# A change to a kernel

A Trainium2 kernel in raw Bass. Each change is traced through the code before it is run; then its result is given, and at the end why.

## The inputs

The reference program's inputs, by name, type and shape:

~~~text
x: float32 [12500, 96]
src: int32 [200000]
dst: int32 [200000]
edge_attr_17: float32 [200000, 17]
edge_attr_32: float32 [200000, 32]
L0_gnn_We: float32 [32, 96]
L0_gnn_be: float32 [96]
L0_gnn_W1: float32 [96, 96]
L0_gnn_b1: float32 [96]
L0_gnn_W2: float32 [96, 96]
L0_gnn_b2: float32 [96]
L0_gnn_gamma: float32 [96]
L0_gnn_beta: float32 [96]
L1_gnn_W1: float32 [96, 17]
L1_gnn_b1: float32 [96]
L1_gnn_W2: float32 [96, 96]
L1_gnn_b2: float32 [96]
L1_gnn_Ws: float32 [96, 96]
L1_gnn_bs: float32 [96]
L1_gnn_Wn: float32 [96, 96]
L1_gnn_bn: float32 [96]
~~~

## The kernel

This version passes the check below. Parts that the changes do not touch are left out, as marked.

~~~python
import concourse.bass as bass
from concourse import mybir
from contextlib import ExitStack
def gnn_two_layers_kernel(
    nc: bass.Bass,
    x: bass.AP,
    src: bass.AP,
    dst: bass.AP,
    edge_attr_17: bass.AP,
    edge_attr_32: bass.AP,
    We: bass.AP,
    be: bass.AP,
    W1: bass.AP,
    b1: bass.AP,
    W2: bass.AP,
    b2: bass.AP,
    gamma: bass.AP,
    beta: bass.AP,
    V1T: bass.AP,
    c1: bass.AP,
    V2T: bass.AP,
    c2: bass.AP,
# ... lines 23 to 27 left out
):
# ... lines 29 to 32 left out
    ALU = mybir.AluOpType
    ACT = mybir.ActivationFunctionType
    AX = mybir.AxisListType
    ds = bass.ds
    P = 128
    N, D = x.shape
    E, F0 = edge_attr_32.shape
    F1 = edge_attr_17.shape[1]
    TILES = 8
    HALF = TILES // 2
    BLOCK = P * TILES
    BLOCKS = -(-E // BLOCK)
    RING = 4
    ROUNDS = BLOCKS // RING
    assert ROUNDS * RING == BLOCKS
    WINDOW = 96
    META = 12
    SHARED = (BLOCKS * BLOCK - E) // TILES
    EPS = 1e-5
    KN = 4
    PN = 125
    CHUNK = KN * PN
    CHUNKS = N // CHUNK
    CHUNK_ROUNDS = CHUNKS // RING
    assert CHUNKS * CHUNK == N and CHUNKS == CHUNK_ROUNDS * RING + 1
    SPLIT = 112
    BLK_A = P
    BLK_B = BLOCKS - BLK_A
    ea_rows = [edge_attr_32.rearrange("(r j) f -> r (j f)", j=TILES),
               edge_attr_17.rearrange("(r j) f -> r (j f)", j=TILES)]
    EA_LAST = E // TILES - P
    x1 = nc.dram_tensor("x1_rows", (N, D), f32).ap()
    ctx = ExitStack()
    with ctx:
        def sb(name, shape, dt=f32):
            return ctx.enter_context(nc.sbuf_tensor(name, shape, dt))
        def sem(name):
            return ctx.enter_context(nc.semaphore(name))
# ... lines 71 to 86 left out
        eps_c = sb("eps_c", [P, 1])
        bias_out = sb("bias_out", [D, 1])
        scale_bn = sb("scale_bn", [D, 1])
        shift_bn = sb("shift_bn", [D, 1])
        bn_tmp = sb("bn_tmp", [D, 2])
        shared = sb("shared", [P, 4 * BLOCK])
        raw = [shared[0:nb, n * BLOCK:(n + 1) * BLOCK].bitcast(i32)
               for n, nb in enumerate((BLK_A, BLK_B, BLK_A, BLK_B))]
        at = 2 * CHUNK
        z = shared[0:D, 0:at].rearrange("d (v n) -> d v n", v=2)
        y, yn = (shared[0:PN, at + n * 2 * KN * D:at + (n + 1) * 2 * KN * D].rearrange("p (v n) -> p v n", v=2)
                 for n in range(2))
        at += 4 * KN * D
        xr = shared[0:PN, at:at + RING * KN * D].rearrange("p (v n) -> p v n", v=RING)
        rowsf = sb("rowsf", [P, 4, BLOCK])
        reach = sb("reach", [P, 2, 2])
        meta = sb("meta", [1, ROUNDS * META], i32)
        diag = sb("diag", [P, 4, P])
        lo_all = sb("lo_all", [P, BLOCKS])
        least = sb("least", [CHUNKS, 2, ROUNDS])
        chunk_end = sb("chunk_end", [CHUNKS, 1])
        passed = sb("passed", [CHUNKS, ROUNDS])
        src_all = sb("src_all", [P, (BLOCKS + RING) * TILES], i32)
# ... lines 110 to 112 left out
        idx = sb("idx", [P, RING, TILES], i32)
# ... lines 114 to 127 left out
        ck_lnmv = sb("ck_lnmv", [PN, KN, 2])
        ck_lnsd = sb("ck_lnsd", [PN, KN])
        ck_lnrs = sb("ck_lnrs", [PN, KN])
        ck_lnnb = sb("ck_lnnb", [PN, KN])
        bnst = sb("bnst", [D, CHUNKS * 6])
        bnmv = sb("bnmv", [D, 2])
        lnst = sb("lnst", [PN, 2, KN * 6])
        lnmv = sb("lnmv", [PN, 2, KN, 2])
        lnsd = sb("lnsd", [PN, 2, KN])
        lnrs = sb("lnrs", [PN, 2, KN])
        lnnb = sb("lnnb", [PN, 2, KN])
        bank = [ctx.enter_context(nc.psum_tensor(f"bank{n}", [P, 512], f32)) for n in range(8)]
        ps_eaT = bank[0]
        ps_ck = bank[1]
        ps_ck_mid = bank[7]
        ps_feat = bank[2:4]
        ps_h = bank[4:6]
        ps_agg = bank[6]
        ps_row = bank[4:6]
        idx_rows_in = [sem(f"idx_rows_in{n}") for n in range(4)]
        weights_in = sem("weights_in")
        meta_set = sem("meta_set")
        least_set = sem("least_set")
        be_split = sem("be_split")
        consts_set = sem("consts_set")
        pads_set = sem("pads_set")
# ... lines 154 to 157 left out
        idx_turned = sem("idx_turned")
        idx_taken = sem("idx_taken")
# ... lines 160 to 164 left out
        idx_ready = sem("idx_ready")
# ... lines 166 to 195 left out
        xr_in = [sem(f"xr_in{n}") for n in range(RING)]
# ... lines 197 to 199 left out
        row_made = sem("row_made")
        y_ready = sem("y_ready")
        lnst_ready = sem("lnst_ready")
        lnmv_ready = sem("lnmv_ready")
        lnsd_ready = sem("lnsd_ready")
        lnrs_ready = sem("lnrs_ready")
        lnnb_ready = sem("lnnb_ready")
        yn_ready = sem("yn_ready")
        stored = [sem(f"stored{n}") for n in range(2)]
        WEIGHT_DMAS = 3 * HALF + 4 + 2 + 7
        STORES = [32 * (CHUNKS // 2 + 1), 32 * (CHUNKS // 2)]
        IDX_GROUPS = [(n, j0) for n in range(4) for j0 in (0, HALF)]
        SHIFTS = [1 << n for n in range((ROUNDS - 1).bit_length())]
        PASSED_SET = 2 * len(SHIFTS) + 2
        META_DUE = 2 * RING
        def each_chunk(eng, body):
            for u in range(RING):
                body(u, u)
            with eng.Fori(1, CHUNK_ROUNDS) as t:
                for u in range(RING):
                    body(t * RING + u, u)
            body(CHUNKS - 1, 0)
        def first(c):
            return isinstance(c, int) and c < 2
        def chunk_reuse(eng, semaphore, c):
            if not first(c):
                eng.wait_ge(semaphore, c - 1)
        class Rounds:
            def __init__(self, eng, name, values):
                self.eng = eng
                self.table = [eng.alloc_register(f"{name}_table{n}") for n in range(values)]
                self.chunk = eng.alloc_register(f"{name}_chunk")
                self.far = eng.alloc_register(f"{name}_far")
                eng.reg_mov(self.far, 0)
            def start_layer(self):
                self.eng.reg_mov(self.chunk, 0)
            def load(self, t, at=0):
                self.eng.load(self.table, meta[0:1, ds(t * META + at, len(self.table))])
            def reach(self, u):
                return (self.eng.snap(self.table[u], min_val=0, max_val=N - 1),
                        self.eng.snap(self.table[RING + u], min_val=0, max_val=N - 1))
            def due(self):
                return self.eng.snap(self.table[-1], min_val=0, max_val=CHUNKS)
            def next_chunk(self):
                return self.eng.snap(self.chunk, min_val=0, max_val=CHUNKS)
            def due_chunk(self):
                return self.eng.snap(self.chunk, min_val=0, max_val=CHUNKS - 1)
            def chunk_done(self):
                self.eng.reg_add(self.chunk, self.chunk, 1)
            def next_far(self):
                self.eng.reg_add(self.far, self.far, 1)
                return self.eng.snap(self.far, min_val=1)
        def chunk_cols(c):
            return ds(c * CHUNK, CHUNK)
        block = ctx.enter_context(nc.Block())
        @block.sync
        def _(sp):
            def rows_of(table):
                return table.rearrange("(q k) f -> q (k f)", k=KN)
            def load_chunk(tile, table, c, semaphore):
                rows = rows_of(table)
                sp.dma_start(tile[0:SPLIT, :], rows[ds(c * PN, SPLIT), :]).then_inc(semaphore, 16)
                sp.dma_start(tile[SPLIT:PN, :], rows[ds(c * PN + SPLIT, PN - SPLIT), :]).then_inc(semaphore, 16)
            def store_chunk(table, c, tile, semaphore):
                rows = rows_of(table)
                sp.dma_start(rows[ds(c * PN, SPLIT), :], tile[0:SPLIT, :]).then_inc(semaphore, 16)
                sp.dma_start(rows[ds(c * PN + SPLIT, PN - SPLIT), :], tile[SPLIT:PN, :]).then_inc(semaphore, 16)
            full = (BLOCKS - 1 - BLK_A) // 16 * 16
            for n, (a, tA, tB) in enumerate([(src, raw[0], raw[1]), (dst, raw[2], raw[3])]):
                v = a[0:(BLOCKS - 1) * BLOCK].rearrange("(b e) -> b e", e=BLOCK)
                sp.dma_start(tA, v[0:BLK_A, :]).then_inc(idx_rows_in[2 * n], 16)
                sp.dma_start(tB[0:full, :], v[BLK_A:BLK_A + full, :]).then_inc(idx_rows_in[2 * n + 1], 16)
                sp.dma_start(tB[full:BLK_B - 1, :], v[BLK_A + full:BLOCKS - 1, :]).then_inc(idx_rows_in[2 * n + 1], 16)
                sp.dma_start(tB[BLK_B - 1:BLK_B, :],
                             a[E - BLOCK:E].rearrange("(b e) -> b e", e=BLOCK)).then_inc(idx_rows_in[2 * n + 1], 16)
            sp.wait_ge(pads_set, 2)
            for k in range(HALF):
# ... lines 277 to 289 left out
            def edges(layer, F, table):
                rounds.start_layer()
                sp.reg_mov(stores, 0)
                def load_edges(start, u, s):
                    sp.wait_ge(eaT_made, s + 1)
                    sp.dma_start(ea[:, u, 0:TILES * F], ea_rows[layer][ds(start, P), :]).then_inc(ea_in[u], 16)
                def stored_so_far():
                    return sp.snap(stores, min_val=0, max_val=CHUNKS - 1)
                def store(c):
                    sp.wait_ge(ck_yn_ready, c + 1)
                    store_chunk(out, c, ck_yn, ck_stored)
                    sp.wait_ge(ck_stored, c * 32 + 32)
                    sp.sem_inc(ck_yn_free, 1)
                    sp.reg_add(stores, stores, 1)
                def load(c):
                    sp.wait_ge(ck_out_ready, c + (layer * CHUNKS + 1))
                    load_chunk(ck_rows, table, c, ck_rows_in)
                def one_round(t):
                    for u in range(RING):
                        last = isinstance(t, int) and t == ROUNDS - 1 and u == RING - 1
                        load_edges(EA_LAST if last else t * (RING * P) + u * P, u, t * RING + (u + layer * BLOCKS))
                    if layer == 0 and isinstance(t, int) and t == 0:
                        sp.wait_ge(meta_set, 3)
                    rounds.load(t, META_DUE)
                    sp.reg_mov(loaded, rounds.chunk)
                    with sp.If(rounds.due() >= rounds.next_chunk() + 1):
                        load(rounds.due_chunk())
                        rounds.chunk_done()
                    if layer:
                        store_if_behind()
                def store_if_behind():
                    with sp.If(sp.snap(loaded, min_val=0, max_val=CHUNKS) >= sp.snap(stores, min_val=0, max_val=CHUNKS) + 1):
                        store(stored_so_far())
                one_round(0)
                with sp.Fori(1, ROUNDS - 1) as t:
                    one_round(t)
                one_round(ROUNDS - 1)
                if layer:
                    sp.reg_mov(loaded, rounds.chunk)
                    store_if_behind()
                with sp.If(rounds.next_chunk() < CHUNKS):
                    with sp.Fori(rounds.next_chunk(), CHUNKS) as c:
                        load(c)
                        if layer:
                            store(c)
            edges(0, F0, x)
            def load(c, u):
                sp.wait_ge(y_ready, c - (RING - 1))
                load_chunk(xr[:, u, :], x, c, xr_in[u])
            def store(c, u):
                sp.wait_ge(yn_ready, c + 1)
                store_chunk(x1, c, yn[:, u % 2, :], stored[u % 2])
            for c in range(RING):
                load_chunk(xr[:, c, :], x, c, xr_in[c])
            with sp.Fori(0, CHUNK_ROUNDS - 1) as t:
                for u in range(RING):
                    store(t * RING + u, u)
                    load(t * RING + (u + RING), u)
            for c in range(CHUNKS - RING - 1, CHUNKS):
                store(c, c % RING)
                if c + RING < CHUNKS:
                    load(c + RING, (c + RING) % RING)
            for v in range(2):
                sp.wait_ge(stored[v], STORES[v])
            edges(1, F1, x1)
            sp.wait_ge(ck_stored, 32 * CHUNKS)
        @block.gpsimd
        def _(pool):
            nc.gpsimd.memset(ident[:, :], 0.0).then_inc(consts_set, 1)
            pool.wait_ge(consts_set, 1)
            nc.gpsimd.affine_select(out=ident[:, :], in_=ident[:, :], compare_op=ALU.not_equal, fill=1.0,
                                    base=0, pattern=[[-1, P]], channel_multiplier=1).then_inc(consts_set, 1)
            nc.gpsimd.memset(We_diag[:, :], 0.0).then_inc(pads_set, 1)
            nc.gpsimd.memset(V1_pad[:, :, :], 0.0).then_inc(pads_set, 1)
            nc.gpsimd.iota(iota_row[:, :], pattern=[[1, WINDOW]], base=0, channel_multiplier=0,
                           allow_small_or_imprecise_dtypes=True).then_inc(consts_set, 1)
            nc.gpsimd.memset(ones[:, :], 1.0).then_inc(consts_set, 1)
            nc.gpsimd.memset(pick3[:, :], 0.0).then_inc(consts_set, 1)
            nc.gpsimd.memset(be_rows[:, :], 0.0).then_inc(consts_set, 1)
            nc.gpsimd.iota(chunk_end[:, :], pattern=[[0, 1]], base=CHUNK, channel_multiplier=CHUNK,
                           allow_small_or_imprecise_dtypes=True).then_inc(consts_set, 1)
            pool.wait_ge(consts_set, 7)
            nc.gpsimd.memset(pick3[0:3, :], 1.0).then_inc(consts_set, 1)
            pool.wait_ge(consts_set, 8)
            nc.gpsimd.memset(hT[D:D + 1, :], 1.0).then_inc(consts_set, 1)
            pool.wait_ge(consts_set, 9)
            nc.gpsimd.memset(eps_c[:, :], EPS).then_inc(consts_set, 1)
            def gather(layer, table):
                with pool.Fori(0, ROUNDS) as t:
                    for u in range(RING):
                        s = t * RING + (u + layer * BLOCKS)
                        pool.wait_ge(idx_ready, s + 1)
                        pool.wait_ge(agg_made, s + 1)
                        pool.sem_inc(pool_waited, 1)
                        for j in range(TILES):
                            nc.gpsimd.indirect_dma_start(
                                out=g[:, u, j * D:(j + 1) * D], out_offset=None, in_=table[:, :],
                                in_offset=bass.IndirectOffsetOnAxis(ap=idx[:, u, j:j + 1].bitcast(u32), axis=0),
                            ).then_inc(rows_in[u], 16)
            def normalize(c, u):
                v = u % 2
                pool.wait_ge(lnnb_ready, c + 1)
                if not first(c):
                    pool.wait_ge(stored[v], 32 * (c // 2) if isinstance(c, int) else (c - v) * 16)
                pool.sem_inc(pool_waited, 1)
                for k in range(KN):
                    last = nc.gpsimd.tensor_scalar(yn[:, v, k * D:(k + 1) * D], y[:, v, k * D:(k + 1) * D],
                                                   lnrs[:, v, k:k + 1], lnnb[:, v, k:k + 1], ALU.mult, ALU.add)
                last.then_inc(yn_ready, 1)
            gather(0, x)
            each_chunk(pool, normalize)
            for v in range(2):
                pool.wait_ge(stored[v], STORES[v])
            gather(1, x1)
        @block.tensor
        def _(pe):
            for q in (eaT_made, eaT_ready, h_made, hT_ready, feat_made, joined, msg_ready, rel_set,
                      onehot_ready, agg_made, agg_added):
                pe.sem_inc(q, RING)
# ... lines 409 to 411 left out
            for q, (n, j0) in enumerate(IDX_GROUPS):
                nb = BLK_B if n % 2 else BLK_A
                pe.wait_ge(rows_cast, n + 1)
                if q >= 6:
                    pe.wait_ge(idx_taken, q - 5)
                for k in range(HALF):
                    last = nc.tensor.transpose(bank[2 + q % 6][:, k * P:k * P + nb],
# ... lines 419 to 422 left out
            pe.wait_ge(consts_set, 10)
            pe.wait_ge(idx_taken, 3)
            for t in range(2):
                nc.tensor.matmul(bank[4][:, t * P * 2:t * P * 2 + BLK_A], ones[:, :], diag[:, 2 * t, :], start=True, stop=True)
# ... lines 427 to 432 left out
            pe.wait_ge(be_split, 9)
            pe.wait_ge(idx_taken, 9)
            pe.wait_ge(meta_set, 3)
            rounds = Rounds(pe, "pe", META_DUE + 1)
            def turn_edges(u, s, uses, F):
                pe.wait_ge(ea_in[u], uses * 16 + 16)
                pe.wait_ge(eaT_ready, s + RING)
                rows = HALF * F
                for h in range(2):
                    last = nc.tensor.transpose(ps_eaT[0:rows, h * P:(h + 1) * P],
                                               ea[:, u, h * rows:(h + 1) * rows], ident[:, :])
                last.then_inc(eaT_made, 1)
            def features0(b, u, s):
                pe.wait_ge(eaT_ready, s + (RING + 1))
                for h in range(2):
                    pe.wait_ge(joined, s * 2 + (RING + h - 1))
                    nc.tensor.matmul(ps_feat[h][:, 0:HALF * D], pick3[:, :], be_rows[:, :], start=True, stop=False)
                    nc.tensor.matmul(ps_feat[h][:, 0:HALF * D], eaT[:, u % 2, h * P:(h + 1) * P], We_diag[:, :],
                                     start=False, stop=True).then_inc(feat_made, 1)
# ... lines 452 to 468 left out
                def window(of):
                    for j in range(TILES):
                        last = nc.tensor.matmul(ps_agg[0:D, 0:WINDOW], g[:, u, j * D:(j + 1) * D], of[:, j, :],
                                                start=(j == 0), stop=(j == TILES - 1))
                    return last
# ... lines 474 to 481 left out
            def chunk_turn(layer, n):
                pe.wait_ge(ck_rows_in, n * 32 + 32)
                pe.wait_ge(ck_out_ready, n + 1)
                for k in range(KN):
                    last = nc.tensor.transpose(ps_ck[0:D, k * PN:(k + 1) * PN], ck_rows[:, k * D:(k + 1) * D],
                                               ident[0:PN, 0:PN])
                last.then_inc(ck_turned, 1)
            def chunk_first_product(layer, c, n):
                pe.wait_ge(ck_in_ready, n + 1)
                pe.wait_ge(ck_mid_ready, n + 1)
                to = ps_ck_mid[0:D, 0:CHUNK]
                if layer == 0:
                    nc.tensor.matmul(to, W1_s[:, :], ck_in[:, :], start=True, stop=True).then_inc(ck_mid_made, 1)
                else:
                    nc.tensor.matmul(to, Wn_s[:, :], aggB[:, chunk_cols(c)], start=True, stop=False)
                    nc.tensor.matmul(to, Ws_s[:, :], ck_in[:, :], start=False, stop=True).then_inc(ck_mid_made, 1)
            def chunk_last(layer, n):
                pe.wait_ge(ck_mid_ready, n + 2)
                if layer == 0:
                    nc.tensor.matmul(ps_ck[0:D, 0:CHUNK], W2_s[:, :], ck_mid[:, :], start=True, stop=True).then_inc(ck_out_made, 1)
                else:
                    for k in range(KN):
                        last = nc.tensor.transpose(ps_ck[0:PN, k * D:(k + 1) * D], ck_mid[:, k * PN:(k + 1) * PN],
                                                   ident[0:D, 0:D])
                    last.then_inc(ck_out_made, 1)
            def edges(layer, F, features, messages_ready):
                rounds.start_layer()
                turn_edges(0, layer * BLOCKS, layer * ROUNDS, F)
                features(0, 0, layer * BLOCKS)
                turn_edges(1, layer * BLOCKS + 1, layer * ROUNDS, F)
                def one_round(t):
                    rounds.load(t)
                    for u in range(RING):
                        final = isinstance(t, int)
                        s = t * RING + (u + layer * BLOCKS)
                        messages_ready(s)
                        aggregate(u, s, *rounds.reach(u))
                        if not (final and u == RING - 1):
                            features(t * RING + (u + 1), (u + 1) % RING, s + 1)
                        if not (final and u >= RING - 2):
                            turn_edges((u + 2) % RING, s + 2, t + (layer * ROUNDS + (u + 2) // RING), F)
                        if u < 3:
                            with pe.If(rounds.due() >= rounds.next_chunk() + 1):
                                c = rounds.due_chunk()
                                n = c + layer * CHUNKS
                                if u == 0:
                                    chunk_turn(layer, n)
                                if u == 1:
                                    chunk_first_product(layer, c, n)
                                if u == 2:
                                    chunk_last(layer, n)
                                    rounds.chunk_done()
                with pe.Fori(0, ROUNDS - 1) as t:
                    one_round(t)
                one_round(ROUNDS - 1)
                pe.wait_ge(agg_added, RING + (layer + 1) * BLOCKS)
                with pe.If(rounds.next_chunk() < CHUNKS):
                    with pe.Fori(rounds.next_chunk(), CHUNKS) as c:
                        n = c + layer * CHUNKS
                        chunk_turn(layer, n)
                        chunk_first_product(layer, c, n)
                        chunk_last(layer, n)
            edges(0, F0, features0, lambda s: pe.wait_ge(msg_ready, s + (RING + 1)))
            def turn_back(c, u):
                v = u % 2
                pe.wait_ge(z_ready, c + 1)
                chunk_reuse(pe, y_ready, c)
                for k in range(KN):
                    last = nc.tensor.transpose(ps_row[v][0:PN, k * D:(k + 1) * D], z[:, v, k * PN:(k + 1) * PN],
                                               ident[0:D, 0:D])
                last.then_inc(row_made, 1)
# ... lines 553 to 555 left out
        def _(act):
            def permuted(t):
                return t.rearrange("d (k p) -> d k p", k=KN)
            def by_node(t):
                return t.rearrange("d (p k) -> d k p", k=KN)
# ... lines 561 to 566 left out
            def edge_features(u, s, rows, read_by, read_count):
                act.wait_ge(eaT_made, s + (RING + 1))
                act.wait_ge(read_by, read_count)
                nc.scalar.copy(eaT[0:rows, u % 2, :], ps_eaT[0:rows, 0:2 * P]).then_inc(eaT_ready, 1)
            def hidden0(n):
                act.wait_ge(ck_mid_made, n + 2)
                act.wait_ge(ck_out_made, n + 1)
                nc.scalar.activation(ck_mid[:, :], ps_ck_mid[0:D, 0:CHUNK], ACT.Relu, bias=b1_c).then_inc(ck_mid_ready, 1)
            def input1(n):
                act.wait_ge(ck_turned, n + 1)
                act.wait_ge(ck_mid_made, n + 1)
                nc.scalar.copy(by_node(ck_in[:, :]), permuted(ps_ck[0:D, 0:CHUNK])).then_inc(ck_in_ready, 1)
            def hidden1(n):
                act.wait_ge(ck_mid_made, n + 2)
                act.wait_ge(ck_out_made, n + 1)
                nc.scalar.activation(permuted(ck_mid[:, :]), by_node(ps_ck_mid[0:D, 0:CHUNK]), ACT.Relu,
                                     bias=bias_out[:, :]).then_inc(ck_mid_ready, 1)
            def deviations1(c):
                act.wait_ge(ck_lnmv_ready, c + 1)
                nc.scalar.activation(ck_lnsd[:, :], ck_lnmv[:, :, 1], ACT.Sqrt, bias=eps_c[0:PN, :]).then_inc(ck_lnsd_ready, 1)
            def edges(layer, one_block, stages):
                rounds.start_layer()
                with act.Fori(0, ROUNDS) as t:
                    rounds.load(t, META_DUE)
                    for u in range(RING):
                        one_block(t * RING + u, u, t * RING + (u + layer * BLOCKS))
                        if u in stages:
                            with act.If(rounds.due() >= rounds.next_chunk() + 1):
                                c = rounds.due_chunk()
                                stages[u](c, c + layer * CHUNKS)
                                if u == max(stages):
                                    rounds.chunk_done()
                with act.If(rounds.next_chunk() < CHUNKS):
                    with act.Fori(rounds.next_chunk(), CHUNKS) as c:
                        for u in sorted(stages):
                            stages[u](c, c + layer * CHUNKS)
            def block0(b, u, s):
                edge_features(u, s, HALF * F0, feat_made, s * 2 + (RING - 2))
                act.wait_ge(joined, s * 2 + (RING + 2))
                nc.scalar.activation(g[:, u, :], g[:, u, :], ACT.Relu).then_inc(msg_ready, 1)
            def block1(b, u, s):
                edge_features(u, s, HALF * F1, h_made, b * 2 + (RING - 2))
                for h in range(2):
                    act.wait_ge(h_made, b * 2 + (RING + h + 1))
                    act.wait_ge(feat_made, s * 2 + (RING + h - 1))
                    nc.scalar.activation(hT[0:D, h * HALF * P:(h + 1) * HALF * P], ps_h[h][0:D, :], ACT.Relu,
                                         bias=c1_c).then_inc(hT_ready, 1)
            edges(0, block0, {2: lambda c, n: hidden0(n)})
            def normalize_roots(c, v):
                act.wait_ge(lnmv_ready, c + 1)
                nc.scalar.activation(lnsd[:, v, :], lnmv[:, v, :, 1], ACT.Sqrt, bias=eps_c[0:PN, :]).then_inc(lnsd_ready, 1)
            act.wait_ge(bn_step, 1)
            nc.scalar.activation(bn_tmp[:, 0:1], bnmv[:, 1:2], ACT.Sqrt, bias=eps_c[0:D, :]).then_inc(bn_step, 1)
            act.wait_ge(bn_step, 6)
            def batch_norm(c, u):
                v = u % 2
                chunk_reuse(act, row_made, c)
                nc.scalar.activation(permuted(z[:, v, :]), by_node(aggA[:, chunk_cols(c)]),
                                     ACT.Relu, bias=shift_bn[:, :], scale=scale_bn[:, :]).then_inc(z_ready, 1)
                if not (isinstance(c, int) and c == 0):
                    normalize_roots(c - 1, 1 - v)
            each_chunk(act, batch_norm)
            normalize_roots(CHUNKS - 1, 0)
            edges(1, block1, {1: lambda c, n: input1(n), 2: lambda c, n: hidden1(n), 3: lambda c, n: deviations1(c)})
        @block.vector
        def _(dve):
            src_v = src_all[:, :].rearrange("p (b j) -> p b j", j=TILES)
            rel_v = rel_all[:, :].rearrange("p (b j) -> p b j", j=TILES)
            for n in range(4):
                nb = BLK_B if n % 2 else BLK_A
                dve.wait_ge(idx_rows_in[n], 48 if n % 2 else 16)
                nc.vector.tensor_copy(rowsf[0:nb, n, :], raw[n]).then_inc(rows_cast, 1)
                if n == 1:
                    for q in range(4):
                        m, j0 = IDX_GROUPS[q]
                        b0, nb = (BLK_A, BLK_B) if m % 2 else (0, BLK_A)
                        dve.wait_ge(idx_turned, q + 1)
                        nc.vector.tensor_copy(src_v[:, b0:b0 + nb, j0:j0 + HALF],
                                              bank[2 + q % 6][:, :].rearrange("p (j b) -> p b j", j=HALF)[:, 0:nb, :]
                                              ).then_inc(idx_taken, 1)
                        if q == 1:
                            dve.wait_ge(idx_taken, 2)
                            for u in range(RING):
                                nc.vector.tensor_copy(idx[:, u, :], src_v[:, u, :]).then_inc(idx_ready, 1)
                    nc.vector.tensor_copy(src_v[:, BLOCKS:BLOCKS + RING, :], src_v[:, 0:RING, :]).then_inc(idx_taken, 1)
            for a, nb in ((0, BLK_A), (1, BLK_B)):
                dve.wait_ge(rows_cast, 3 + a)
                for t, op in ((0, ALU.min), (1, ALU.max)):
                    nc.vector.tensor_reduce(reach[0:nb, a, t:t + 1], rowsf[0:nb, 2 + a, :], axis=AX.X, op=op).then_inc(reach_set, 1)
            dve.wait_ge(reach_set, 4)
            dve.wait_ge(consts_set, 2)
            for t in range(2):
                for a, nb in ((0, BLK_A), (1, BLK_B)):
                    nc.vector.tensor_scalar(diag[0:nb, 2 * t + a, 0:nb], ident[0:nb, 0:nb], reach[0:nb, a, t:t + 1], None,
                                            ALU.mult).then_inc(diag_set, 1)
            dve.wait_ge(idx_turned, len(IDX_GROUPS) + 1)
            nc.vector.tensor_copy(lo_all[:, :], bank[4][:, 0:BLOCKS]).then_inc(diag_set, 1)
            meta_v = meta[:, :].rearrange("o (t m) -> o t m", m=META)
# ... lines 665 to 671 left out
            for q in range(4, 8):
                m, j0 = IDX_GROUPS[q]
                b0, nb = (BLK_A, BLK_B) if m % 2 else (0, BLK_A)
                for k in range(HALF):
                    last = nc.vector.tensor_tensor(rel_v[:, b0:b0 + nb, j0 + k], bank[2 + q % 6][:, k * P:k * P + nb],
                                                   lo_all[:, b0:b0 + nb], ALU.subtract)
                last.then_inc(idx_taken, 1)
            for n, shift in enumerate(SHIFTS):
                a, b = least[:, n % 2, :], least[:, (n + 1) % 2, :]
                dve.wait_ge(least_set, 2 * n + 1)
                nc.vector.tensor_copy(b[:, ROUNDS - shift:], a[:, ROUNDS - shift:]).then_inc(least_set, 1)
                nc.vector.tensor_tensor(b[:, 0:ROUNDS - shift], a[:, 0:ROUNDS - shift], a[:, shift:], ALU.min).then_inc(least_set, 1)
            dve.wait_ge(least_set, 2 * len(SHIFTS) + 1)
            dve.wait_ge(consts_set, 10)
            nc.vector.tensor_scalar(passed[:, :], least[:, len(SHIFTS) % 2, :], chunk_end[:, :], None,
# ... lines 687 to 709 left out
            def input0(c, n):
                dve.wait_ge(ck_turned, n + 1)
                dve.wait_ge(ck_mid_made, n + 1)
                nc.vector.tensor_tensor(ck_in[:, :].rearrange("d (p k) -> d k p", k=KN),
                                        ps_ck[0:D, 0:CHUNK].rearrange("d (k p) -> d k p", k=KN),
                                        aggA[:, chunk_cols(c)].rearrange("d (p k) -> d k p", k=KN),
                                        ALU.add).then_inc(ck_in_ready, 1)
            def result0(c, n):
                chunk = aggA[:, chunk_cols(c)]
                dve.wait_ge(ck_out_made, n + 2)
                nc.vector.tensor_scalar(chunk, ps_ck[0:D, 0:CHUNK], b2_c, None, ALU.add).then_inc(ck_out_ready, 1)
                dve.wait_ge(ck_out_ready, n + 2)
                nc.vector.bn_stats(bnst[:, ds(c * 6, 6)], chunk).then_inc(stats_ready, 1)
            def result1(c, n):
                dve.wait_ge(ck_out_made, n + 2)
                nc.vector.tensor_tensor(ck_y[:, :], ps_ck[0:PN, 0:KN * D], ck_rows[:, :], ALU.add).then_inc(ck_out_ready, 1)
                dve.wait_ge(ck_out_ready, n + 2)
                for k in range(KN):
                    last = nc.vector.bn_stats(ck_lnst[:, 6 * k:6 * k + 6], ck_y[:, k * D:(k + 1) * D])
                last.then_inc(ck_lnst_ready, 1)
                dve.wait_ge(ck_lnst_ready, c + 1)
                dve.sem_inc(dve_waited, 1)
                for k in range(KN):
                    last = nc.vector.bn_aggr(ck_lnmv[:, k, :], ck_lnst[:, 6 * k:6 * k + 6])
                last.then_inc(ck_lnmv_ready, 1)
            def normalized1(c, n):
                dve.wait_ge(ck_lnsd_ready, c + 1)
                nc.vector.reciprocal(ck_lnrs[:, :], ck_lnsd[:, :]).then_inc(ck_lnrs_ready, 1)
                dve.wait_ge(ck_lnrs_ready, c + 1)
                nc.vector.scalar_tensor_tensor(out=ck_lnnb[:, :], in0=ck_lnmv[:, :, 0], scalar=-1.0, in1=ck_lnrs[:, :],
                                               op0=ALU.mult, op1=ALU.mult).then_inc(ck_lnnb_ready, 1)
                dve.wait_ge(ck_lnnb_ready, c + 1)
                dve.wait_ge(ck_yn_free, c + 1)
                for k in range(KN):
                    last = nc.vector.tensor_scalar(ck_yn[:, k * D:(k + 1) * D], ck_y[:, k * D:(k + 1) * D],
                                                   ck_lnrs[:, k:k + 1], ck_lnnb[:, k:k + 1], ALU.mult, ALU.add)
                last.then_inc(ck_yn_ready, 1)
            def edges(layer, op, early, late):
                agg = (aggA, aggB)[layer]
                rounds.start_layer()
                def build_onehot(to, of):
                    for j in range(TILES):
                        last = nc.vector.tensor_scalar(to[:, j, :], iota_row[:, :], of[:, j:j + 1], None, ALU.is_equal)
                    return last
                def add_window(start):
                    return nc.vector.tensor_tensor(agg[:, ds(start, WINDOW)], ps_agg[0:D, 0:WINDOW],
                                                   agg[:, ds(start, WINDOW)], ALU.add)
                with dve.Fori(0, ROUNDS) as t:
                    rounds.load(t)
                    for u in range(RING):
                        b = t * RING + u
                        s = t * RING + (u + layer * BLOCKS)
                        lo, hi = rounds.reach(u)
                        nc.vector.tensor_copy(rel[:, :], rel_all[:, ds(b * TILES, TILES)]).then_inc(rel_set, 1)
                        nc.vector.tensor_copy(rel_far[:, :], rel_all[:, ds(b * TILES, TILES)]).then_inc(rel_set, 1)
                        dve.wait_ge(rel_set, s * 2 + (RING + 2))
                        build_onehot(onehot, rel).then_inc(onehot_ready, 1)
                        if u in early:
                            with dve.If(rounds.due() >= rounds.next_chunk() + 1):
                                c = rounds.due_chunk()
                                early[u](c, c + layer * CHUNKS)
                        dve.wait_ge(rows_in[u], t * (16 * TILES) + (layer * ROUNDS + 1) * (16 * TILES))
                        for h in range(2):
                            half = g[:, u, h * HALF * D:(h + 1) * HALF * D]
                            dve.wait_ge(feat_made, s * 2 + (RING + h + 1))
                            nc.vector.tensor_tensor(half, ps_feat[h][:, 0:HALF * D], half, op).then_inc(joined, 1)
                        nc.vector.tensor_copy(idx[:, u, :], src_all[:, ds((b + RING) * TILES, TILES)]).then_inc(idx_ready, 1)
                        with dve.If(hi >= lo + WINDOW):
                            with dve.Fori(lo + WINDOW, hi + 1, WINDOW) as w:
                                f = rounds.next_far()
                                nc.vector.tensor_scalar(rel_far[:, :], rel_far[:, :], -float(WINDOW), None,
                                                        ALU.add).then_inc(far_rel_set, 1)
                                dve.wait_ge(far_rel_set, f)
                                build_onehot(onehot_far, rel_far).then_inc(far_onehot, 1)
                                dve.wait_ge(far_made, f)
                                add_window(w).then_inc(far_added, 1)
                                dve.wait_ge(far_added, f)
                        dve.wait_ge(agg_made, s + (RING + 1))
                        add_window(lo).then_inc(agg_added, 1)
                        dve.wait_ge(agg_added, s + (RING + 1))
                        if u in late or u == RING - 1:
                            with dve.If(rounds.due() >= rounds.next_chunk() + 1):
                                if u in late:
                                    c = rounds.due_chunk()
                                    late[u](c, c + layer * CHUNKS)
                                if u == RING - 1:
                                    rounds.chunk_done()
                with dve.If(rounds.next_chunk() < CHUNKS):
                    with dve.Fori(rounds.next_chunk(), CHUNKS) as c:
                        for stage in (*early.values(), *late.values()):
                            stage(c, c + layer * CHUNKS)
            edges(0, ALU.add, {1: input0, 3: result0}, {})
            dve.wait_ge(stats_ready, CHUNKS)
            nc.vector.bn_aggr(bnmv[:, :], bnst[:, :]).then_inc(bn_step, 1)
            dve.wait_ge(bn_step, 2)
            nc.vector.reciprocal(bn_tmp[:, 1:2], bn_tmp[:, 0:1]).then_inc(bn_step, 1)
            dve.wait_ge(bn_step, 3)
            nc.vector.tensor_tensor(scale_bn[:, :], bn_tmp[:, 1:2], gamma_c, ALU.mult).then_inc(bn_step, 1)
            dve.wait_ge(bn_step, 4)
            nc.vector.scalar_tensor_tensor(out=shift_bn[:, :], in0=bnmv[:, 0:1], scalar=-1.0, in1=scale_bn[:, :],
                                           op0=ALU.mult, op1=ALU.mult).then_inc(bn_step, 1)
            dve.wait_ge(bn_step, 5)
            nc.vector.tensor_tensor(shift_bn[:, :], shift_bn[:, :], beta_c, ALU.add).then_inc(bn_step, 1)
            def stats(c, u):
                v = u % 2
                dve.wait_ge(row_made, c + 1)
                dve.wait_ge(xr_in[u], 32 * (c // RING + 1) if isinstance(c, int) else (c - u) * (32 // RING) + 32)
                chunk_reuse(dve, yn_ready, c)
                nc.vector.tensor_tensor(y[:, v, :], ps_row[v][0:PN, 0:KN * D], xr[:, u, :], ALU.add).then_inc(y_ready, 1)
                dve.wait_ge(y_ready, c + 1)
                for k in range(KN):
                    last = nc.vector.bn_stats(lnst[:, v, 6 * k:6 * k + 6], y[:, v, k * D:(k + 1) * D])
                last.then_inc(lnst_ready, 1)
                dve.wait_ge(lnst_ready, c + 1)
                chunk_reuse(dve, lnsd_ready, c)
                dve.sem_inc(dve_waited, 1)
                for k in range(KN):
                    last = nc.vector.bn_aggr(lnmv[:, v, k, :], lnst[:, v, 6 * k:6 * k + 6])
                last.then_inc(lnmv_ready, 1)
            def factors(c, v):
                dve.wait_ge(lnsd_ready, c + 1)
                nc.vector.reciprocal(lnrs[:, v, :], lnsd[:, v, :]).then_inc(lnrs_ready, 1)
                dve.wait_ge(lnrs_ready, c + 1)
                nc.vector.scalar_tensor_tensor(out=lnnb[:, v, :], in0=lnmv[:, v, :, 0], scalar=-1.0, in1=lnrs[:, v, :],
                                               op0=ALU.mult, op1=ALU.mult).then_inc(lnnb_ready, 1)
            def norm_chunk(c, u):
                stats(c, u)
                if not (isinstance(c, int) and c == 0):
                    factors(c - 1, 1 - u % 2)
            each_chunk(dve, norm_chunk)
            factors(CHUNKS - 1, 0)
            edges(1, ALU.mult, {3: result1}, {3: normalized1})
_INS = ['x', 'src', 'dst', 'edge_attr_17', 'edge_attr_32', 'L0_gnn_We', 'L0_gnn_be', 'L0_gnn_W1', 'L0_gnn_b1',
        'L0_gnn_W2', 'L0_gnn_b2', 'L0_gnn_gamma', 'L0_gnn_beta', 'L1_gnn_W1', 'L1_gnn_b1', 'L1_gnn_W2', 'L1_gnn_b2',
        'L1_gnn_Ws', 'L1_gnn_bs', 'L1_gnn_Wn', 'L1_gnn_bn']
_TRANSPOSED = ('L1_gnn_W1', 'L1_gnn_W2', 'L1_gnn_Ws', 'L1_gnn_Wn')
_OUTS = [((12500, 96), 'float32')]
def kernel(**inputs):
# ... lines 848 to 853 left out
    for name in _INS:
# ... lines 855 to 857 left out
        args.append(nc.dram_tensor(f"in_{name}_dram", a.shape, _mybir.dt.from_np(a.dtype), kind="ExternalInput").ap())
    for i, (shape, dtype) in enumerate(_OUTS):
        dt = _mybir.dt.from_np(_np.dtype(dtype))
        args.append(nc.dram_tensor(f"out_{i}_dram", shape, dt, kind="ExternalOutput").ap())
# ... lines 862 to 866 left out
~~~

## The check

Each version is built for the chip and then run in the instruction-level simulator with its race detector on. The run must end, and the outputs must be finite and agree with the reference within bounds. A version can fail by a data race, a semaphore race, a deadlock, NaN or inf, wrong values, a read of memory that it has not written, or a refusal by the build. The simulator fills memory that was never written with NaN and refuses most reads of bytes that still belong to an earlier tile.

## Change 1, to the kernel above

~~~diff
--- before.py
+++ after.py
@@ -92,13 +92,12 @@
         shared = sb("shared", [P, 4 * BLOCK])
         raw = [shared[0:nb, n * BLOCK:(n + 1) * BLOCK].bitcast(i32)
                for n, nb in enumerate((BLK_A, BLK_B, BLK_A, BLK_B))]
-        at = 2 * CHUNK
-        z = shared[0:D, 0:at].rearrange("d (v n) -> d v n", v=2)
-        y, yn = (shared[0:PN, at + n * 2 * KN * D:at + (n + 1) * 2 * KN * D].rearrange("p (v n) -> p v n", v=2)
+        z = shared[0:D, 0:2 * CHUNK].rearrange("d (v n) -> d v n", v=2)
+        xr = shared[0:PN, 2 * CHUNK:2 * CHUNK + RING * KN * D].rearrange("p (v n) -> p v n", v=RING)
+        shared_f = sb("shared_f", [P, 4 * BLOCK])
+        rowsf = shared_f[:, :].rearrange("p (n b) -> p n b", n=4)
+        y, yn = (shared_f[0:PN, n * RING * KN * D:(n + 1) * RING * KN * D].rearrange("p (v n) -> p v n", v=RING)
                  for n in range(2))
-        at += 4 * KN * D
-        xr = shared[0:PN, at:at + RING * KN * D].rearrange("p (v n) -> p v n", v=RING)
-        rowsf = sb("rowsf", [P, 4, BLOCK])
         reach = sb("reach", [P, 2, 2])
         meta = sb("meta", [1, ROUNDS * META], i32)
         diag = sb("diag", [P, 4, P])
@@ -131,11 +130,11 @@
         ck_lnnb = sb("ck_lnnb", [PN, KN])
         bnst = sb("bnst", [D, CHUNKS * 6])
         bnmv = sb("bnmv", [D, 2])
-        lnst = sb("lnst", [PN, 2, KN * 6])
-        lnmv = sb("lnmv", [PN, 2, KN, 2])
-        lnsd = sb("lnsd", [PN, 2, KN])
-        lnrs = sb("lnrs", [PN, 2, KN])
-        lnnb = sb("lnnb", [PN, 2, KN])
+        lnst = sb("lnst", [PN, RING, KN * 6])
+        lnmv = sb("lnmv", [PN, RING, KN, 2])
+        lnsd = sb("lnsd", [PN, RING, KN])
+        lnrs = sb("lnrs", [PN, RING, KN])
+        lnnb = sb("lnnb", [PN, RING, KN])
         bank = [ctx.enter_context(nc.psum_tensor(f"bank{n}", [P, 512], f32)) for n in range(8)]
         ps_eaT = bank[0]
         ps_ck = bank[1]
@@ -144,6 +143,7 @@
         ps_h = bank[4:6]
         ps_agg = bank[6]
         ps_row = bank[4:6]
+        first_idx_in = sem("first_idx_in")
         idx_rows_in = [sem(f"idx_rows_in{n}") for n in range(4)]
         weights_in = sem("weights_in")
         meta_set = sem("meta_set")
@@ -205,9 +205,9 @@
         lnrs_ready = sem("lnrs_ready")
         lnnb_ready = sem("lnnb_ready")
         yn_ready = sem("yn_ready")
-        stored = [sem(f"stored{n}") for n in range(2)]
+        stored = [sem(f"stored{n}") for n in range(RING)]
         WEIGHT_DMAS = 3 * HALF + 4 + 2 + 7
-        STORES = [32 * (CHUNKS // 2 + 1), 32 * (CHUNKS // 2)]
+        STORES = [32 * len(range(n, CHUNKS, RING)) for n in range(RING)]
         IDX_GROUPS = [(n, j0) for n in range(4) for j0 in (0, HALF)]
         SHIFTS = [1 << n for n in range((ROUNDS - 1).bit_length())]
         PASSED_SET = 2 * len(SHIFTS) + 2
@@ -219,11 +219,13 @@
                 for u in range(RING):
                     body(t * RING + u, u)
             body(CHUNKS - 1, 0)
-        def first(c):
-            return isinstance(c, int) and c < 2
-        def chunk_reuse(eng, semaphore, c):
-            if not first(c):
-                eng.wait_ge(semaphore, c - 1)
+        def chunk_reuse(eng, semaphore, c, slots=2):
+            if not (isinstance(c, int) and c < slots):
+                eng.wait_ge(semaphore, c - (slots - 1))
+        def lag(c, steps):
+            return not (isinstance(c, int) and c < steps)
+        def uses_before(c, u):
+            return 32 * (c // RING) if isinstance(c, int) else (c - u) * (32 // RING)
         class Rounds:
             def __init__(self, eng, name, values):
                 self.eng = eng
@@ -264,6 +266,7 @@
                 rows = rows_of(table)
                 sp.dma_start(rows[ds(c * PN, SPLIT), :], tile[0:SPLIT, :]).then_inc(semaphore, 16)
                 sp.dma_start(rows[ds(c * PN + SPLIT, PN - SPLIT), :], tile[SPLIT:PN, :]).then_inc(semaphore, 16)
+            sp.dma_start(idx[:, :, :], src[0:RING * BLOCK].rearrange("(u p j) -> p u j", p=P, j=TILES)).then_inc(first_idx_in, 16)
             full = (BLOCKS - 1 - BLK_A) // 16 * 16
             for n, (a, tA, tB) in enumerate([(src, raw[0], raw[1]), (dst, raw[2], raw[3])]):
                 v = a[0:(BLOCKS - 1) * BLOCK].rearrange("(b e) -> b e", e=BLOCK)
@@ -334,23 +337,24 @@
                             store(c)
             edges(0, F0, x)
             def load(c, u):
-                sp.wait_ge(y_ready, c - (RING - 1))
+                chunk_reuse(sp, y_ready, c, RING)
                 load_chunk(xr[:, u, :], x, c, xr_in[u])
             def store(c, u):
                 sp.wait_ge(yn_ready, c + 1)
-                store_chunk(x1, c, yn[:, u % 2, :], stored[u % 2])
-            for c in range(RING):
-                load_chunk(xr[:, c, :], x, c, xr_in[c])
-            with sp.Fori(0, CHUNK_ROUNDS - 1) as t:
+                store_chunk(x1, c, yn[:, u, :], stored[u])
+            AHEAD = 2 * RING - 1
+            for c in range(AHEAD):
+                load(c, c % RING)
+            with sp.Fori(0, CHUNK_ROUNDS - 2) as t:
                 for u in range(RING):
+                    load(t * RING + (u + AHEAD), (u + AHEAD) % RING)
                     store(t * RING + u, u)
-                    load(t * RING + (u + RING), u)
-            for c in range(CHUNKS - RING - 1, CHUNKS):
+            for c in range((CHUNK_ROUNDS - 2) * RING, CHUNKS):
+                if c + AHEAD < CHUNKS:
+                    load(c + AHEAD, (c + AHEAD) % RING)
                 store(c, c % RING)
-                if c + RING < CHUNKS:
-                    load(c + RING, (c + RING) % RING)
-            for v in range(2):
-                sp.wait_ge(stored[v], STORES[v])
+            for n in range(RING):
+                sp.wait_ge(stored[n], STORES[n])
             edges(1, F1, x1)
             sp.wait_ge(ck_stored, 32 * CHUNKS)
         @block.gpsimd
@@ -387,19 +391,20 @@
                                 in_offset=bass.IndirectOffsetOnAxis(ap=idx[:, u, j:j + 1].bitcast(u32), axis=0),
                             ).then_inc(rows_in[u], 16)
             def normalize(c, u):
-                v = u % 2
                 pool.wait_ge(lnnb_ready, c + 1)
-                if not first(c):
-                    pool.wait_ge(stored[v], 32 * (c // 2) if isinstance(c, int) else (c - v) * 16)
+                if lag(c, RING):
+                    pool.wait_ge(stored[u], uses_before(c, u))
                 pool.sem_inc(pool_waited, 1)
                 for k in range(KN):
-                    last = nc.gpsimd.tensor_scalar(yn[:, v, k * D:(k + 1) * D], y[:, v, k * D:(k + 1) * D],
-                                                   lnrs[:, v, k:k + 1], lnnb[:, v, k:k + 1], ALU.mult, ALU.add)
+                    last = nc.gpsimd.tensor_scalar(yn[:, u, k * D:(k + 1) * D], y[:, u, k * D:(k + 1) * D],
+                                                   lnrs[:, u, k:k + 1], lnnb[:, u, k:k + 1], ALU.mult, ALU.add)
                 last.then_inc(yn_ready, 1)
+            pool.wait_ge(first_idx_in, 16)
+            pool.sem_inc(idx_ready, RING)
             gather(0, x)
             each_chunk(pool, normalize)
-            for v in range(2):
-                pool.wait_ge(stored[v], STORES[v])
+            for n in range(RING):
+                pool.wait_ge(stored[n], STORES[n])
             gather(1, x1)
         @block.tensor
         def _(pe):
@@ -612,9 +617,9 @@
                     nc.scalar.activation(hT[0:D, h * HALF * P:(h + 1) * HALF * P], ps_h[h][0:D, :], ACT.Relu,
                                          bias=c1_c).then_inc(hT_ready, 1)
             edges(0, block0, {2: lambda c, n: hidden0(n)})
-            def normalize_roots(c, v):
+            def normalize_roots(c, u):
                 act.wait_ge(lnmv_ready, c + 1)
-                nc.scalar.activation(lnsd[:, v, :], lnmv[:, v, :, 1], ACT.Sqrt, bias=eps_c[0:PN, :]).then_inc(lnsd_ready, 1)
+                nc.scalar.activation(lnsd[:, u, :], lnmv[:, u, :, 1], ACT.Sqrt, bias=eps_c[0:PN, :]).then_inc(lnsd_ready, 1)
             act.wait_ge(bn_step, 1)
             nc.scalar.activation(bn_tmp[:, 0:1], bnmv[:, 1:2], ACT.Sqrt, bias=eps_c[0:D, :]).then_inc(bn_step, 1)
             act.wait_ge(bn_step, 6)
@@ -623,10 +628,11 @@
                 chunk_reuse(act, row_made, c)
                 nc.scalar.activation(permuted(z[:, v, :]), by_node(aggA[:, chunk_cols(c)]),
                                      ACT.Relu, bias=shift_bn[:, :], scale=scale_bn[:, :]).then_inc(z_ready, 1)
-                if not (isinstance(c, int) and c == 0):
-                    normalize_roots(c - 1, 1 - v)
+                if lag(c, 2):
+                    normalize_roots(c - 2, (u - 2) % RING)
             each_chunk(act, batch_norm)
-            normalize_roots(CHUNKS - 1, 0)
+            for c in (CHUNKS - 2, CHUNKS - 1):
+                normalize_roots(c, c % RING)
             edges(1, block1, {1: lambda c, n: input1(n), 2: lambda c, n: hidden1(n), 3: lambda c, n: deviations1(c)})
         @block.vector
         def _(dve):
@@ -644,10 +650,6 @@
                         nc.vector.tensor_copy(src_v[:, b0:b0 + nb, j0:j0 + HALF],
                                               bank[2 + q % 6][:, :].rearrange("p (j b) -> p b j", j=HALF)[:, 0:nb, :]
                                               ).then_inc(idx_taken, 1)
-                        if q == 1:
-                            dve.wait_ge(idx_taken, 2)
-                            for u in range(RING):
-                                nc.vector.tensor_copy(idx[:, u, :], src_v[:, u, :]).then_inc(idx_ready, 1)
                     nc.vector.tensor_copy(src_v[:, BLOCKS:BLOCKS + RING, :], src_v[:, 0:RING, :]).then_inc(idx_taken, 1)
             for a, nb in ((0, BLK_A), (1, BLK_B)):
                 dve.wait_ge(rows_cast, 3 + a)
@@ -810,34 +812,43 @@
                                            op0=ALU.mult, op1=ALU.mult).then_inc(bn_step, 1)
             dve.wait_ge(bn_step, 5)
             nc.vector.tensor_tensor(shift_bn[:, :], shift_bn[:, :], beta_c, ALU.add).then_inc(bn_step, 1)
+            def add_input(c, u):
+                dve.wait_ge(row_made, c + 1)
+                dve.wait_ge(xr_in[u], uses_before(c, u) + 32)
+                chunk_reuse(dve, yn_ready, c, RING)
+                nc.vector.tensor_tensor(y[:, u, :], ps_row[u % 2][0:PN, 0:KN * D], xr[:, u, :], ALU.add).then_inc(y_ready, 1)
             def stats(c, u):
-                v = u % 2
-                dve.wait_ge(row_made, c + 1)
-                dve.wait_ge(xr_in[u], 32 * (c // RING + 1) if isinstance(c, int) else (c - u) * (32 // RING) + 32)
-                chunk_reuse(dve, yn_ready, c)
-                nc.vector.tensor_tensor(y[:, v, :], ps_row[v][0:PN, 0:KN * D], xr[:, u, :], ALU.add).then_inc(y_ready, 1)
                 dve.wait_ge(y_ready, c + 1)
                 for k in range(KN):
-                    last = nc.vector.bn_stats(lnst[:, v, 6 * k:6 * k + 6], y[:, v, k * D:(k + 1) * D])
+                    last = nc.vector.bn_stats(lnst[:, u, 6 * k:6 * k + 6], y[:, u, k * D:(k + 1) * D])
                 last.then_inc(lnst_ready, 1)
+            def mean_and_variance(c, u):
                 dve.wait_ge(lnst_ready, c + 1)
-                chunk_reuse(dve, lnsd_ready, c)
                 dve.sem_inc(dve_waited, 1)
                 for k in range(KN):
-                    last = nc.vector.bn_aggr(lnmv[:, v, k, :], lnst[:, v, 6 * k:6 * k + 6])
+                    last = nc.vector.bn_aggr(lnmv[:, u, k, :], lnst[:, u, 6 * k:6 * k + 6])
                 last.then_inc(lnmv_ready, 1)
-            def factors(c, v):
+            def inverse(c, u):
                 dve.wait_ge(lnsd_ready, c + 1)
-                nc.vector.reciprocal(lnrs[:, v, :], lnsd[:, v, :]).then_inc(lnrs_ready, 1)
+                nc.vector.reciprocal(lnrs[:, u, :], lnsd[:, u, :]).then_inc(lnrs_ready, 1)
+            def offset(c, u):
                 dve.wait_ge(lnrs_ready, c + 1)
-                nc.vector.scalar_tensor_tensor(out=lnnb[:, v, :], in0=lnmv[:, v, :, 0], scalar=-1.0, in1=lnrs[:, v, :],
+                nc.vector.scalar_tensor_tensor(out=lnnb[:, u, :], in0=lnmv[:, u, :, 0], scalar=-1.0, in1=lnrs[:, u, :],
                                                op0=ALU.mult, op1=ALU.mult).then_inc(lnnb_ready, 1)
             def norm_chunk(c, u):
+                if lag(c, 2):
+                    inverse(c - 2, (u - 2) % RING)
+                add_input(c, u)
+                if lag(c, 2):
+                    offset(c - 2, (u - 2) % RING)
+                if lag(c, 1):
+                    mean_and_variance(c - 1, (u - 1) % RING)
                 stats(c, u)
-                if not (isinstance(c, int) and c == 0):
-                    factors(c - 1, 1 - u % 2)
             each_chunk(dve, norm_chunk)
-            factors(CHUNKS - 1, 0)
+            mean_and_variance(CHUNKS - 1, (CHUNKS - 1) % RING)
+            for c in (CHUNKS - 2, CHUNKS - 1):
+                inverse(c, c % RING)
+                offset(c, c % RING)
             edges(1, ALU.mult, {3: result1}, {3: normalized1})
 _INS = ['x', 'src', 'dst', 'edge_attr_17', 'edge_attr_32', 'L0_gnn_We', 'L0_gnn_be', 'L0_gnn_W1', 'L0_gnn_b1',
         'L0_gnn_W2', 'L0_gnn_b2', 'L0_gnn_gamma', 'L0_gnn_beta', 'L1_gnn_W1', 'L1_gnn_b1', 'L1_gnn_W2', 'L1_gnn_b2',
~~~

### Trace

1. Hunks in order.
- Memory: `z` and `xr` stay in `shared`; the new `shared_f` holds `rowsf`, with `y` and `yn` (four slots each) over it.
- `lnst`, `lnmv`, `lnsd`, `lnrs`, `lnnb` go from 2 to RING slots.
- New semaphore `first_idx_in`; `stored` becomes four semaphores; `STORES` is recomputed.
- Helpers: `chunk_reuse` gains `slots`; `lag` and `uses_before` are new.
- SP: a DMA fills `idx`; chunk loads run 7 ahead.
- Pool: `normalize` uses slot u; Pool itself adds RING to `idx_ready`.
- ACT: `normalize_roots` lags 2.
- DVE: the `if q == 1` block (one wait, four `idx` copies) goes; `stats` and `factors` split into five stages.

2. Layout. BLOCK is 1024, so `shared` has 4096 columns. `z` takes 0:1000 and `xr` 1000:2536. In `shared_f`, `y` is 0:1536 and `yn` 1536:3072. `rowsf` had the same 4096 columns, so SBUF grows only by the small statistics tiles.

3. Can `y` or `yn` overwrite `rowsf` while it is read? Its readers are the PE transposes and the DVE `tensor_reduce`. DVE waits `dve.wait_ge(idx_turned, len(IDX_GROUPS) + 1)` and `dve.wait_ge(reach_set, 4)` long before the first `add_input`. Pool's `yn` write follows `lnnb_ready` from DVE. Closed.

4. Who writes `idx` before the first gather? SP's DMA does, from `src[0:RING * BLOCK]` as `(u p j) -> p u j`, so `idx[p,u,j]` is edge u*1024+p*8+j. That agrees with `ea_rows`, whose row b*128+p holds eight edges j. The exact transposed slice for `src_v` is left out. Pool waits `first_idx_in` 16, the full count of one DMA.

5. Is `idx_ready` met by mixed increments? Pool adds 4 before `gather`. Waits s=0..3 ask for 1..4, already met in Pool's own order. For s=4 the wait is 5, and DVE's increment for u=0 follows `rows_in[0]` at 128, hence the Pool gather. DVE's overwrite of `idx[:, 0, :]` is behind the same wait, so it also follows the DMA. Closed.

6. Removed block. What went with it is `dve.wait_ge(idx_taken, 2)` as well as the four copies. Those copies read `src_v[:, u, :]`, but a later line also reads those bytes:
`nc.vector.tensor_copy(src_v[:, BLOCKS:BLOCKS + RING, :], src_v[:, 0:RING, :])`.
Columns 0:RING were written by the copies of q=0 (j 0..3, b 0..127) and q=1 (j 4..7), each raising `idx_taken`. Only the removed wait made DVE observe these two increments before that read.

7. Does another wait cover it? Between them DVE waits `idx_turned` 2, 3 and 4. Group q=2 and q=3 transposes on PE wait `rows_cast` n+1 = 2, raised by the n=1 cast before any `idx_taken`. PE waits on `idx_taken` only from q=6 (value 1) and q=7 (value 2), and again at `pe.wait_ge(idx_taken, 3)`. So `idx_turned` at 4 carries no knowledge of `idx_taken` 2. The q=2 and q=3 copies write blocks from 128 on and order nothing by semaphore.

8. Can DVE queue order stand in? The Trainium skill on VectorE says that the DRAIN does not make a same-engine read-after-write safe, and that the compiler treats such a read as needing a semaphore. It also records that one intervening DVE op removed the stale read on silicon. Two copies intervene here, so values may well come out right, yet nothing formal orders the pair. The rest of this kernel puts a wait at such reads: `dve.wait_ge(rows_cast, 3 + a)`, `dve.wait_ge(y_ready, c + 1)`, `dve.wait_ge(agg_added, ...)`. The pair is an unordered write and read on every schedule.

9. SP loads: N=12500 gives CHUNKS 25 and CHUNK_ROUNDS 6. The prologue loads 0..6; load 6 waits `y_ready` 3. The loop t=0..3 loads 7..22 and stores 0..15. The tail c=16..24 loads 23 and 24 and stores the rest. Every chunk is handled once.

10. Does loading ahead of the store deadlock? load(12) waits `y_ready` 9; `add_input(8)` waits `yn_ready` 5; `normalize(4)` waits `stored[0]` 32, from store(0), issued earlier. In general load(c+7) needs store(c-5), already issued. The first waits, `y_ready` 3 and 4, need no store. Closed.

11. Stage order, c=2: DVE `inverse(0)` needs ACT root 0, issued in `batch_norm(2)`, whose `row_made` 1 holds; `lnmv_ready` 1 comes from `norm_chunk(1)`. At c=24, `inverse(22)` and mean 23 run, then mean 24, and ACT's roots 23 and 24 follow. No cycle.

12. Slot reuse over four. `add_input(c)` waits `yn_ready` c-3, so `normalize(c-4)` has read `y`. `inverse(c)` follows `add_input(c+1)`, which saw `yn_ready` c-2, covering `lnrs` and `lnnb`; for c=24, `add_input(24)` saw 21. `lnmv` is safe because `inverse(c-4)` waited for ACT's root and that `yn_ready` wait implies `offset(c-4)` finished. The dropped `chunk_reuse(dve, lnsd_ready, c)` is therefore covered.

13. Counts. `STORES` is 224, 192, 192, 192. `uses_before(24, 0)` is 192, six earlier uses. For a middle c=t*4+u it is 32t. `xr_in[u]` is waited at that plus 32, and the next load into the slot waits for the consuming `y_ready`. These agree.

14. Weighing: the new pipeline, aliasing and `idx` DMA all close on named waits. The deletion leaves the pad copy of `src_v[:, 0:RING, :]` without the wait that ordered it after its writers on DVE. That comes early, before DVE runs any layer, on every schedule. The forecast is a reported data race on `src_all`; the remaining doubt is whether the two intervening DVE copies count as ordering.

Verdict before the run: it fails with a data race (chance of passing: 17 in 100).

### Result

The version failed with a data race.

~~~text
RaceCondition: Single-core race (core 0)
READ(src_all) without proper synchronization with prior op WRITE(src_all) which is DVE instruction #3, but this READ is only synchronized with DVE instructions through #2.
Prior Instruction I-3345 : DVE TensorCopy wait:S[idx_turned]>=1 out=[dt.int32@src_all_set:[[1600, 128], [8, 128], [1, 4]]] in=[dt.float32@bank2_set:[[512, 128], [1, 128], [128, 4]]]  update:S[idx_taken]++1
Current Instruction I-3352 : DVE TensorCopy out=[dt.int32@src_all_set+1568:[[1600, 128], [1, 32]]] in=[dt.int32@src_all_set:[[1600, 128], [1, 32]]]  update:S[idx_taken]++1
~~~

## Trying a fix

Step 6 found this. The read is I-3352, the pad copy of `src_v[:, 0:RING, :]`; the prior write is I-3345, DVE #3, the q=0 copy, beyond #2. A wait for all four earlier `idx_taken` increments, directly before the pad copy, orders both writers and leaves none uncounted.

~~~diff
--- before.py
+++ after.py
@@ -651,4 +651,5 @@
                                               bank[2 + q % 6][:, :].rearrange("p (j b) -> p b j", j=HALF)[:, 0:nb, :]
                                               ).then_inc(idx_taken, 1)
+                    dve.wait_ge(idx_taken, 4)
                     nc.vector.tensor_copy(src_v[:, BLOCKS:BLOCKS + RING, :], src_v[:, 0:RING, :]).then_inc(idx_taken, 1)
             for a, nb in ((0, BLK_A), (1, BLK_B)):
~~~

The q=0 to q=3 copies raise `idx_taken` to exactly 4 and stand before the new wait, so it cannot deadlock; the pad copy still makes it 5, and the later total of 9 is unchanged. Both writers of blocks 0 to 3 are then complete. The remaining risk is a second fault hidden behind this early one, in the left-out lines, the direct `idx` load or the four-slot pipeline; their printed waits agree, so a pass is likely. Chance of passing: 88 in 100.

The patched version passed the check.

The passing run confirms that `dve.wait_ge(idx_taken, 4)` cures the fault for the check; the patched version was not run on a chip. It adds more order than needed: the value 4 also counts the q=2 and q=3 copies, whose blocks 128 to 195 the pad copy neither reads nor writes. The change itself stays whole. The same wait with 2 at the deleted block's place would be another mend.

## Why change 1 failed

The rule comes from the message and the Trainium skill's VectorE page: a read of what an earlier instruction on the same engine wrote needs a semaphore wait or an explicit drain. Before the change, the `dve.wait_ge(idx_taken, 2)` in the deleted block supplied it for the pad copy as well. The page also measured that one intervening DVE op removes the stale read, and two copies stand after the later writer, so by that measurement a chip is likely unharmed; not run.

On a chip. Only the checker objects to this; by the code and the pages no harm to the result on a chip follows (not run).

The trace in hindsight. Steps 6 and 7 decided it. Step 7's "PE waits on `idx_taken` only from q=6 (value 1) and q=7 (value 2), and again at" 3 is incomplete: `pe.wait_ge(idx_taken, 9)` is printed too, with no effect here. Step 10's "The first waits, `y_ready` 3 and 4" is wrong: load(4) waits 1, load(5) 2, load(6) 3, load(7) 4; its conclusion survives. Steps 3 and 7 lean on PE's `idx_turned` increments, none of which is printed. The first result settles step 14's doubt: intervening copies do not count as ordering for the checker. The patched version passes with the pipeline, aliasing and `idx` DMA that steps 2 to 5 and 9 to 13 closed.

To carry over. When a block is deleted because its own work moved elsewhere, list each wait inside it and check whether a later instruction on the same engine's queue reads or writes data that only that wait had ordered.
